# Earlier reload of the residual tiles and earlier preparation of the second norm's film weights in the attention blocks of a graph network kernel

A Trainium2 kernel in raw Bass, reviewed for correctness before it was run.

## The reference

~~~python
import numpy as np
import jax
import jax.numpy as jnp
def _softmax(x, axis=-1):
    return jax.nn.softmax(x, axis=axis)
def _gelu(x):
    return jax.nn.gelu(x, approximate=True)
def _silu(x):
    return jax.nn.silu(x)
def _sigmoid(x):
    return jax.nn.sigmoid(x)
def _layernorm(x, axis=-1, eps=1e-05):
    m = jnp.mean(x, axis=axis, keepdims=True)
    v = jnp.var(x, axis=axis, keepdims=True)
    return (x - m) / jnp.sqrt(v + eps)
def _scatter_add(tgt, idx, src, axis=0):
    return tgt.at[idx].add(src)
def _segment_sum(src, seg, n):
    return jax.ops.segment_sum(src, seg, n)
kernel_name = 'mk_gnn_resnorm_d2_gnn_r8_f70c3b'
def setup_inputs(seed: int=0):
    np.random.seed(seed)
    _w = jnp.asarray
    def _rec_inputs():
        import jax
        import jax.numpy as jnp
        _gk = jax.random.key(seed)
        x = -8.776e-05 + 1 * jax.random.normal(jax.random.fold_in(_gk, 1), (1250, 512), jnp.float32)
        _s = jax.random.randint(jax.random.fold_in(_gk, 2), (10000,), 0, 1250, jnp.int32)
        _d = jax.random.randint(jax.random.fold_in(_gk, 3), (10000,), 0, 1250, jnp.int32)
        _loop = jnp.arange(1250, dtype=jnp.int32)
        src = jnp.concatenate([_s, _d, _loop])
        dst = jnp.concatenate([_d, _s, _loop])
        _o = jnp.argsort(dst, stable=True)
        src = src[_o]
        dst = dst[_o]
        node_vec1 = jax.random.uniform(jax.random.fold_in(_gk, 13), (1250, 1), jnp.float32, 0.0, 0.999957)
        return (x, src, dst, node_vec1)
    x, src, dst, node_vec1 = _rec_inputs()
    def _L0_gnn_setup():
        import jax, jax.numpy as jnp
        import numpy as np
        N_NODES = 1250
        N_EDGES = 20000
        D_IN = 512
        D_HID = 1024
        key = jax.random.key(seed)
        ks = jax.random.split(key, 8)
        feat = jax.random.normal(ks[0], (N_NODES, D_IN), dtype=jnp.float32)
        W1 = jax.random.normal(ks[1], (D_IN, D_HID), dtype=jnp.float32) * (1.0 / np.sqrt(D_IN))
        b1 = jnp.zeros((D_HID,), dtype=jnp.float32)
        W2 = jax.random.normal(ks[2], (D_HID, D_IN), dtype=jnp.float32) * (1.0 / np.sqrt(D_HID))
        b2 = jnp.zeros((D_IN,), dtype=jnp.float32)
        eps = jnp.zeros((1,), dtype=jnp.float32)
        src = jax.random.randint(ks[3], (N_EDGES,), 0, N_NODES, dtype=jnp.int32)
        dst = jax.random.randint(ks[4], (N_EDGES,), 0, N_NODES, dtype=jnp.int32)
        return {'feat': feat, 'W1': W1, 'b1': b1, 'W2': W2, 'b2': b2, 'eps': eps, 'src': src, 'dst': dst}
    _L0_gnn_all = _L0_gnn_setup()
    _L0_gnn_in = {k: v for k, v in _L0_gnn_all.items() if k in ('W1', 'b1', 'W2', 'b2', 'eps')}
    del _L0_gnn_all
    def _L1_gnn_setup():
        import jax, jax.numpy as jnp
        import numpy as np
        N_NODES = 40962
        LATENT_DIM = 512
        N_EDGES = 81924
        NUM_BLOCKS = 4
        NUM_HEADS = 4
        NUM_FREQ = 32
        BASE_PERIOD = 16
        NOISE_EMB_DIM = 16
        EPS = 1e-05
        def _cond_layer_norm(x, cond, sw, sb, bw, bb):
            mu = jnp.mean(x, axis=-1, keepdims=True)
            var = jnp.var(x, axis=-1, keepdims=True)
            xn = (x - mu) * jax.lax.rsqrt(var + EPS)
            scale = cond @ sw + sb
            bias = cond @ bw + bb
            return xn * (1.0 + scale) + bias
        def _sparse_attention(x, src, dst, wq, bq, wk, bk, wv, bv, wo, bo):
            N, D = x.shape
            H, Dh = (NUM_HEADS, D // NUM_HEADS)
            q = (x @ wq + bq).reshape(N, H, Dh) * Dh ** (-0.5)
            k = (x @ wk + bk).reshape(N, H, Dh)
            v = (x @ wv + bv).reshape(N, H, Dh)
            scores = jnp.einsum('ehd,ehd->eh', q[src], k[dst])
            smax = jax.ops.segment_max(scores, src, num_segments=N)
            ex = jnp.exp(scores - smax[src])
            denom = jax.ops.segment_sum(ex, src, num_segments=N)
            attn = ex / denom[src]
            out = jax.ops.segment_sum(attn[:, :, None] * v[dst], src, num_segments=N)
            return out.reshape(N, D) @ wo + bo
        def _forward(x, edge_index, noise_levels, f_w1, f_b1, f_w2, f_b2, s1_w, s1_b, b1_w, b1_b, wq, bq, wk, bk, wv, bv, wo, bo, s2_w, s2_b, b2_w, b2_b, m_w1, m_b1, m_w2, m_b2):
            src, dst = (edge_index[0], edge_index[1])
            freqs = jnp.arange(1, NUM_FREQ + 1, dtype=x.dtype) * (2.0 * np.pi / BASE_PERIOD)
            ph = noise_levels * freqs
            emb = jnp.concatenate([jnp.sin(ph), jnp.cos(ph)], axis=-1)
            cond = jax.nn.silu(emb @ f_w1 + f_b1) @ f_w2 + f_b2
            for i in range(NUM_BLOCKS):
                y = _cond_layer_norm(x, cond, s1_w[i], s1_b[i], b1_w[i], b1_b[i])
                y = _sparse_attention(y, src, dst, wq[i], bq[i], wk[i], bk[i], wv[i], bv[i], wo[i], bo[i])
                x = x + y
                y = _cond_layer_norm(x, cond, s2_w[i], s2_b[i], b2_w[i], b2_b[i])
                y = jax.nn.relu(y @ m_w1[i] + m_b1[i]) @ m_w2[i] + m_b2[i]
                x = x + y
            return x
        key = jax.random.key(seed)
        ks = jax.random.split(key, 20)
        def w(k, shape, s=0.02):
            return jax.random.normal(k, shape, dtype=jnp.float32) * s
        D, B, C = (LATENT_DIM, NUM_BLOCKS, NOISE_EMB_DIM)
        z = lambda *s: jnp.zeros(s, jnp.float32)
        return {'latent_mesh_nodes': jax.random.normal(ks[0], (N_NODES, D), dtype=jnp.float32), 'edge_index': jax.random.randint(ks[1], (2, N_EDGES), 0, N_NODES, dtype=jnp.int32), 'noise_levels': jax.random.uniform(ks[2], (N_NODES, 1), dtype=jnp.float32), 'f_w1': w(ks[3], (2 * NUM_FREQ, C)), 'f_b1': z(C), 'f_w2': w(ks[4], (C, C)), 'f_b2': z(C), 's1_w': w(ks[5], (B, C, D)), 's1_b': z(B, D), 'b1_w': w(ks[6], (B, C, D)), 'b1_b': z(B, D), 'wq': w(ks[7], (B, D, D)), 'bq': z(B, D), 'wk': w(ks[8], (B, D, D)), 'bk': z(B, D), 'wv': w(ks[9], (B, D, D)), 'bv': z(B, D), 'wo': w(ks[10], (B, D, D)), 'bo': z(B, D), 's2_w': w(ks[11], (B, C, D)), 's2_b': z(B, D), 'b2_w': w(ks[12], (B, C, D)), 'b2_b': z(B, D), 'm_w1': w(ks[13], (B, D, D)), 'm_b1': z(B, D), 'm_w2': w(ks[14], (B, D, D)), 'm_b2': z(B, D)}
    _L1_gnn_all = _L1_gnn_setup()
    _L1_gnn_in = {k: v for k, v in _L1_gnn_all.items() if k in ('f_w1', 'f_b1', 'f_w2', 'f_b2', 's1_w', 's1_b', 'b1_w', 'b1_b', 'wq', 'bq', 'wk', 'bk', 'wv', 'bv', 'wo', 'bo', 's2_w', 's2_b', 'b2_w', 'b2_b', 'm_w1', 'm_b1', 'm_w2', 'm_b2')}
    del _L1_gnn_all
    return {'x': x, 'src': src, 'dst': dst, 'node_vec1': node_vec1, 'L0_gnn_W1': _L0_gnn_in['W1'], 'L0_gnn_b1': _L0_gnn_in['b1'], 'L0_gnn_W2': _L0_gnn_in['W2'], 'L0_gnn_b2': _L0_gnn_in['b2'], 'L0_gnn_eps': _L0_gnn_in['eps'], 'L1_gnn_f_w1': _L1_gnn_in['f_w1'], 'L1_gnn_f_b1': _L1_gnn_in['f_b1'], 'L1_gnn_f_w2': _L1_gnn_in['f_w2'], 'L1_gnn_f_b2': _L1_gnn_in['f_b2'], 'L1_gnn_s1_w': _L1_gnn_in['s1_w'], 'L1_gnn_s1_b': _L1_gnn_in['s1_b'], 'L1_gnn_b1_w': _L1_gnn_in['b1_w'], 'L1_gnn_b1_b': _L1_gnn_in['b1_b'], 'L1_gnn_wq': _L1_gnn_in['wq'], 'L1_gnn_bq': _L1_gnn_in['bq'], 'L1_gnn_wk': _L1_gnn_in['wk'], 'L1_gnn_bk': _L1_gnn_in['bk'], 'L1_gnn_wv': _L1_gnn_in['wv'], 'L1_gnn_bv': _L1_gnn_in['bv'], 'L1_gnn_wo': _L1_gnn_in['wo'], 'L1_gnn_bo': _L1_gnn_in['bo'], 'L1_gnn_s2_w': _L1_gnn_in['s2_w'], 'L1_gnn_s2_b': _L1_gnn_in['s2_b'], 'L1_gnn_b2_w': _L1_gnn_in['b2_w'], 'L1_gnn_b2_b': _L1_gnn_in['b2_b'], 'L1_gnn_m_w1': _L1_gnn_in['m_w1'], 'L1_gnn_m_b1': _L1_gnn_in['m_b1'], 'L1_gnn_m_w2': _L1_gnn_in['m_w2'], 'L1_gnn_m_b2': _L1_gnn_in['m_b2']}
def reference(x, src, dst, node_vec1, L0_gnn_W1, L0_gnn_b1, L0_gnn_W2, L0_gnn_b2, L0_gnn_eps, L1_gnn_f_w1, L1_gnn_f_b1, L1_gnn_f_w2, L1_gnn_f_b2, L1_gnn_s1_w, L1_gnn_s1_b, L1_gnn_b1_w, L1_gnn_b1_b, L1_gnn_wq, L1_gnn_bq, L1_gnn_wk, L1_gnn_bk, L1_gnn_wv, L1_gnn_bv, L1_gnn_wo, L1_gnn_bo, L1_gnn_s2_w, L1_gnn_s2_b, L1_gnn_b2_w, L1_gnn_b2_b, L1_gnn_m_w1, L1_gnn_m_b1, L1_gnn_m_w2, L1_gnn_m_b2):
    import jax
    import jax.numpy as jnp
    def _L0_gnn_ref(feat, W1, b1, W2, b2, eps, src, dst):
        import jax, jax.numpy as jnp
        import numpy as np
        N_NODES = 1250
        N_EDGES = 20000
        D_IN = 512
        D_HID = 1024
        msgs = feat[src]
        neigh = jax.ops.segment_sum(msgs, dst, num_segments=feat.shape[0])
        rst = (1.0 + eps[0]) * feat + neigh
        h = jnp.maximum(rst @ W1 + b1, 0.0)
        h = h @ W2 + b2
        return h + feat
    def _L1_gnn_ref(latent_mesh_nodes, edge_index, noise_levels, f_w1, f_b1, f_w2, f_b2, s1_w, s1_b, b1_w, b1_b, wq, bq, wk, bk, wv, bv, wo, bo, s2_w, s2_b, b2_w, b2_b, m_w1, m_b1, m_w2, m_b2):
        import jax, jax.numpy as jnp
        import numpy as np
        N_NODES = 40962
        LATENT_DIM = 512
        N_EDGES = 81924
        NUM_BLOCKS = 4
        NUM_HEADS = 4
        NUM_FREQ = 32
        BASE_PERIOD = 16
        NOISE_EMB_DIM = 16
        EPS = 1e-05
        def _cond_layer_norm(x, cond, sw, sb, bw, bb):
            mu = jnp.mean(x, axis=-1, keepdims=True)
            var = jnp.var(x, axis=-1, keepdims=True)
            xn = (x - mu) * jax.lax.rsqrt(var + EPS)
            scale = cond @ sw + sb
            bias = cond @ bw + bb
            return xn * (1.0 + scale) + bias
        def _sparse_attention(x, src, dst, wq, bq, wk, bk, wv, bv, wo, bo):
            N, D = x.shape
            H, Dh = (NUM_HEADS, D // NUM_HEADS)
            q = (x @ wq + bq).reshape(N, H, Dh) * Dh ** (-0.5)
            k = (x @ wk + bk).reshape(N, H, Dh)
            v = (x @ wv + bv).reshape(N, H, Dh)
            scores = jnp.einsum('ehd,ehd->eh', q[src], k[dst])
            smax = jax.ops.segment_max(scores, src, num_segments=N)
            ex = jnp.exp(scores - smax[src])
            denom = jax.ops.segment_sum(ex, src, num_segments=N)
            attn = ex / denom[src]
            out = jax.ops.segment_sum(attn[:, :, None] * v[dst], src, num_segments=N)
            return out.reshape(N, D) @ wo + bo
        def _forward(x, edge_index, noise_levels, f_w1, f_b1, f_w2, f_b2, s1_w, s1_b, b1_w, b1_b, wq, bq, wk, bk, wv, bv, wo, bo, s2_w, s2_b, b2_w, b2_b, m_w1, m_b1, m_w2, m_b2):
            src, dst = (edge_index[0], edge_index[1])
            freqs = jnp.arange(1, NUM_FREQ + 1, dtype=x.dtype) * (2.0 * np.pi / BASE_PERIOD)
            ph = noise_levels * freqs
            emb = jnp.concatenate([jnp.sin(ph), jnp.cos(ph)], axis=-1)
            cond = jax.nn.silu(emb @ f_w1 + f_b1) @ f_w2 + f_b2
            for i in range(NUM_BLOCKS):
                y = _cond_layer_norm(x, cond, s1_w[i], s1_b[i], b1_w[i], b1_b[i])
                y = _sparse_attention(y, src, dst, wq[i], bq[i], wk[i], bk[i], wv[i], bv[i], wo[i], bo[i])
                x = x + y
                y = _cond_layer_norm(x, cond, s2_w[i], s2_b[i], b2_w[i], b2_b[i])
                y = jax.nn.relu(y @ m_w1[i] + m_b1[i]) @ m_w2[i] + m_b2[i]
                x = x + y
            return x
        return _forward(latent_mesh_nodes, edge_index, noise_levels, f_w1, f_b1, f_w2, f_b2, s1_w, s1_b, b1_w, b1_b, wq, bq, wk, bk, wv, bv, wo, bo, s2_w, s2_b, b2_w, b2_b, m_w1, m_b1, m_w2, m_b2)
    edge_index = jnp.stack([src, dst])
    x = _layernorm(x + _L0_gnn_ref(x, L0_gnn_W1, L0_gnn_b1, L0_gnn_W2, L0_gnn_b2, L0_gnn_eps, src, dst), axis=-1)
    x = _layernorm(x + _L1_gnn_ref(x, edge_index, node_vec1, L1_gnn_f_w1, L1_gnn_f_b1, L1_gnn_f_w2, L1_gnn_f_b2, L1_gnn_s1_w, L1_gnn_s1_b, L1_gnn_b1_w, L1_gnn_b1_b, L1_gnn_wq, L1_gnn_bq, L1_gnn_wk, L1_gnn_bk, L1_gnn_wv, L1_gnn_bv, L1_gnn_wo, L1_gnn_bo, L1_gnn_s2_w, L1_gnn_s2_b, L1_gnn_b2_w, L1_gnn_b2_b, L1_gnn_m_w1, L1_gnn_m_b1, L1_gnn_m_w2, L1_gnn_m_b2), axis=-1)
    return x
_drawn_inputs = setup_inputs
def setup_inputs(seed=0):
    import zlib
    import numpy as np
    out = dict(_drawn_inputs(seed))
    spreads = {'L0_gnn_b1': (0.0, 0.419),
     'L0_gnn_b2': (0.0, 0.287),
     'L1_gnn_f_b1': (0.0, 0.8),
     'L1_gnn_f_b2': (0.0, 0.8),
     'L1_gnn_s1_b': (0.0, 0.682),
     'L1_gnn_b1_b': (0.0, 0.39),
     'L1_gnn_bq': (0.0, 0.8),
     'L1_gnn_bk': (0.0, 0.8),
     'L1_gnn_bv': (0.0, 0.1),
     'L1_gnn_bo': (0.0, 0.1),
     'L1_gnn_s2_b': (0.0, 0.552),
     'L1_gnn_b2_b': (0.0, 0.578),
     'L1_gnn_m_b1': (0.0, 0.1),
     'L1_gnn_m_b2': (0.0, 0.1)}
    factors = {'node_vec1': 8.0,
     'L1_gnn_f_w1': 8.0,
     'L1_gnn_f_w2': 8.0,
     'L1_gnn_s1_w': 8.0,
     'L1_gnn_b1_w': 8.0,
     'L1_gnn_wq': 7.564,
     'L1_gnn_wk': 7.442,
     'L1_gnn_s2_w': 8.0,
     'L1_gnn_b2_w': 8.0}
    for name, (base, spread) in spreads.items():
        noise = np.random.default_rng([zlib.crc32(name.encode()), seed]).standard_normal(out[name].shape)
        drawn = base * np.exp(spread * noise) if base else spread * noise
        out[name] = jnp.asarray(drawn.astype(out[name].dtype))
    for name, factor in factors.items():
        out[name] = (out[name] * factor).astype(out[name].dtype)
    return out
~~~

## The kernel before

This version passed the check below.

Parts that the change does not touch are left out, as marked.

~~~python
from contextlib import ExitStack
import numpy as np
import concourse.bass as bass
from concourse import mybir
ALU = mybir.AluOpType
ACT = mybir.ActivationFunctionType
AX = mybir.AxisListType
F32 = mybir.dt.float32
F32R = mybir.dt.float32r
BF16 = mybir.dt.bfloat16
F16 = mybir.dt.float16
I32 = mybir.dt.int32
P = 128
N = 1250
D = 512
E = 21250
H1 = 1024
L = 4
H = 4
KD = D // P
NT = -(-N // P)
NP = NT * P
ET = 125
NE = E // ET
HOT = 4
NEP = 2 * NE + 4
NOTHING = -1e30
LOWEST = -1e29
EPS = 1e-5
BANK = 512
ROUND = 12582912.0
TWO_PI = (6.28125, 0.0019353071693331003, 1.0253131677018246e-11)
GROUPS = [(0, 512), (512, 512), (1024, N - 1024)]
TILES_OF = [range(0, 4), range(4, 8), range(8, NT)]
NG = NT // 2
QUARTERS = 4
QUARTER = NP // QUARTERS
PIECE = QUARTER // QUARTERS
UNITS = [(g, h, s) for g in range(NG) for h in range(H) for s in range(2)]
def rows(t):
    return min(P, N - t * P)
ON_SCALAR = ("XT", "H", "M1", "T", "K")
ON_VECTOR = ("NB", "C1", "C2", "Y", "WO", "FS", "FB", "T", "M2", "Q", "K", "V")
STEPS = ("W", "OS", "QP", "N0", "SIN", "EXP", "AV", "S0", "W2", "HS")
MASK_PLACE = (0, 1, 2, 3, 0, 2, 3, 0, 2, 3)
HALVES = (range(0, NT // 2), range(NT // 2, NT))
# ... lines 47 to 64 left out
def turned_and_dense(product, dense, weights):
    jobs = []
    for i in range(NT + 1):
        if i < NT:
            jobs.append((product, i, 0))
        if i >= 1:
            jobs += [("FS", i - 1, 0), ("FB", i - 1, 0)]
        if 4 <= i < 4 + KD:
            jobs.append(("W", weights, i - 4))
        if i >= 3:
            jobs.append(("T", i - 3, 0))
        if product == "Y" and i < NT:
            jobs.append(("N0", i, 0))
    jobs += [(dense, m, 0) for m in range(KD)]
# ... lines 79 to 128 left out
def gnn_kernel(nc, x_in, src, dst, noise, W1, b1, W2, b2, eps0, f_w1, f_b1, f_w2, f_b2, s1_w, s1_b,
               b1_w, b1_b, wq, bq, wk, bk, wv, bv, wo, bo, s2_w, s2_b, b2_w, b2_b, m_w1, m_b1,
               m_w2, m_b2, out):
    l0 = Counts(l0_jobs(), first=6)
    qkv0 = Counts(qkv_jobs("Y"), l0)
    wo_m1 = Counts(wo_m1_jobs())
    m2_qkv = Counts(qkv_jobs("M2"), wo_m1)
    m2_last = Counts(m2_last_jobs(), wo_m1)
    start, per = qkv0.end, m2_qkv.end
    for counted in (qkv0, m2_qkv):
        assert all(counted.bank["V", t, 0] > 2 for t in range(NT - 3, NT))
    U = len(UNITS)
    GH = NG * H
# ... lines 142 to 152 left out
    W_IN_BLOCK = {"WO": 3, "M1": 4, "M2": 5, "Q": 6, "K": 7, "V": 8}
# ... lines 154 to 162 left out
    x_spill = nc.dram_tensor("x_spill", (NT * P, D), F32, kind="Internal").ap()
    rec_dram = nc.dram_tensor("rec_dram", (4, 2 * P), F32, kind="Internal").ap()
    x_first = nc.dram_tensor("x_first", (NT * P, D), F32, kind="Internal").ap()
    mask_dram = nc.dram_tensor("mask_dram", (NT, P, NP), F32, kind="Internal").ap()
    with ExitStack() as ctx:
        def sb(name, shape, dt=F32):
            return ctx.enter_context(nc.sbuf_tensor(name, shape, dt))
        def sem(name):
            return ctx.enter_context(nc.semaphore(name))
# ... lines 172 to 177 left out
        ve = sb("ve", [P, NT])
        half = sb("half", [P, 1])
        minus_one = sb("minus_one", [P, 1])
        small = sb("small", [P, 2, 4])
# ... lines 182 to 189 left out
        SLAB = [("x", 20480), ("v_low", 5120), ("cond", 5024), ("q", 20480), ("kh", 40960), ("v", 20480), ("yp", 40960), ("q_parts", 4096),
# ... lines 191 to 221 left out
        def masked_of(u):
            n = u % 2
            return masked_s[0:rows(n + 2 * UNITS[u][0]), n, 0:N] if u else s_first[:, 0:N]
        def turn_bank(half, R):
            return ps_flat[:, (3 + 2 * half) * BANK:(3 + 2 * half) * BANK + NT // 2 * P].rearrange("p (t r) -> p t r", r=P)[:, :, 0:R]
        def sums(gh, wd):
            return ps[:, 7, gh % 2 * 2 * P:gh % 2 * 2 * P + wd]
        def turned_places(gh, half):
            first = HALVES[half][0]
            return slice(first + half * (gh % 2) * (NT // 2), first + half * (gh % 2) * (NT // 2) + NT // 2)
        y = at("y", 0, "y", [P, 3, D])
        film = at("film", 0, "film", [96, 2 * D], F32R)
# ... lines 234 to 279 left out
        ps = ctx.enter_context(nc.psum_tensor("ps", [P, 8, BANK], F32))
# ... lines 281 to 304 left out
        mask_in = [sem(f"mask_in_{n}") for n in range(4)]
        padded = sem("padding_cleared")
        w_in = [sem("w_in_first"), sem("w_in_second")]
        w_high, w_ready = sem("w_high"), sem("w_ready")
        bqk_in, mb1_in, film_in = sem("bq_bk_in"), sem("m_b1_in"), sem("film_in")
        bv_in, bo_in, mb2_in = sem("bv_in"), sem("bo_in"), sem("m_b2_in")
        film_hi, film_ready = sem("film_high"), sem("film_ready")
        q_high, q_ready = sem("q_high"), sem("q_ready")
        o_high, o_ready = sem("o_high"), sem("o_ready")
        h_high, h_ready = sem("h_high"), sem("h_ready")
        scored, masked, negm_s, exp_done = sem("scored"), sem("masked"), sem("neg_max"), sem("exp_done")
        den_s, rec_ready, rec_turned, scaled = sem("denominator"), sem("reciprocal"), sem("reciprocal_turned"), sem("head_scaled")
        rec_clear = sem("reciprocals_cleared")
        rec_saved = [sem(f"reciprocal_saved_{n}") for n in range(2)]
        rep_in = [sem(f"reciprocal_spread_{n}") for n in range(4)]
        v_high, v_ready = sem("v_high"), sem("v_ready")
        x_spilled, x_back = sem("x_spilled"), [sem(f"x_back_{t}") for t in range(NT)]
        turned, p_high, p_ready, summed, head_out = sem("turned"), sem("weights_high"), sem("weights_ready"), sem("summed"), sem("head_out")
        x1_saved, x1_in, x1_late, added, y_out, out_s = sem("x1_saved"), sem("x1_in"), sem("x1_late"), sem("x1_added"), sem("y_out"), sem("out_written")
        passed = sem("passed_waits")
        block = ctx.enter_context(nc.Block())
        def quarter(n):
            return n * QUARTER, min(QUARTER, N - n * QUARTER)
        EXACT = 4096
        CONSTS = 12
        QUADS_AT, BEFORE_AT = 2 ** 8, 2 ** 14
        TILES_DONE = 13
        FIRST_LOAD, LATER_LOADS = range(0, 4, 4), range(4, NT, 4)
        def load_edge_tiles(engine, loads):
            found = []
            for j in loads:
                n = min(4, NT - j)
                _, packed = nc.values_load_multi_w_load_instructions(table[0:1, j:j + n], engines=(engine,), min_val=0,
                                                                     max_val=2 ** 24 - 1)
                found += packed
# ... lines 340 to 346 left out
        def _(sp):
# ... lines 348 to 362 left out
            def load_row(n, b, i, s_):
                sp.dma_start(row_bias[:, n, :], b[bass.ds(i, 1)].broadcast_to([P, D])).then_inc(s_, 16)
            def load_film(i, sw, sb_, bw, bb):
                for c, (wt, bt) in enumerate(((sw, sb_), (bw, bb))):
                    for r in range(3):
# ... lines 368 to 378 left out
            for n in range(QUARTERS):
                for half in range(2):
                    sp.dma_start(f_first[32 * n:32 * n + 32, half, 16 * n:16 * n + 16],
                                 f_w1[32 * half:32 * half + 32]).then_inc(small_in, 16)
                sp.dma_start(f_second[16 * n:16 * n + 16, n, :], f_w2[:, :]).then_inc(small_in, 16)
                sp.dma_start(f_bias[16 * n:16 * n + 16, 0:1], f_b1.rearrange("(p o) -> p o", o=1)).then_inc(small_in, 16)
# ... lines 385 to 392 left out
            sp.wait_ge(padded, 2)
            load_film(0, s1_w, s1_b, b1_w, b1_b)
            sp.wait_ge(made, l0.made["NB", KD - 1, 2])
            load_x(x_again)
            sp.dma_start(w2_l0[:], W2.rearrange("(k p) n -> p k n", p=P)).then_inc(w2_in, 16)
            sp.wait_ge(made, l0.end[0])
            load_w("Q", wq, 0)
            sp.wait_ge(l0_twice, 2 * NT)
            load_row(2, m_b2, 0, mb2_in)
            for t in range(NT):
                sp.wait_ge(l0_ready, t + 1)
                sp.dma_start(x_first[t * P:t * P + rows(t)], x[0:rows(t), t, :]).then_inc(x1_saved, 16)
            load_w("K", wk, 0)
            def load_mask(t):
                sp.dma_start(masks[MASK_PLACE[t]][:], mask_dram[t]).then_inc(mask_in[MASK_PLACE[t]], 16)
            def spill_x(i):
                for t in range(NT):
                    sp.wait_ge(biased, i * 2 * NT + t + 1)
                    sp.dma_start(x_spill[t * P:t * P + rows(t)], x[0:rows(t), t, :]).then_inc(x_spilled, 16)
            def reload_x(t):
                sp.dma_start(x[0:rows(t), t, :], x_spill[t * P:t * P + rows(t)]).then_inc(x_back[t], 16)
            def attention_loads(jl, c, i):
                sp.wait_ge(made, c.made + jl.made["Q", KD - 1, 2])
                load_w("V", wv, i)
                load_mask(0)
                sp.wait_ge(made, c.made + jl.made["K", KD - 1, 2])
                load_w("WO", wo, i)
                load_mask(1)
            spill_x(0)
            attention_loads(qkv0, zero_now, 0)
            def save_reciprocals(gh, i):
                sp.wait_ge(rec_turned, i * GH + gh + 1)
                for k in range(2):
                    sp.dma_start(rec_dram[gh % 4, k * P:(k + 1) * P].rearrange("(b r) -> b r", r=32),
                                 rec_rows[k:P:32, gh % 4, :]).then_inc(rec_saved[gh % 2], 16)
            def spread_reciprocals(gh, i):
                wd = rows(2 * (gh // H)) + rows(2 * (gh // H) + 1)
                sp.wait_ge(rec_saved[gh % 2], (i * (GH // 2) + gh // 2 + 1) * 32)
                sp.dma_start(rep[:, gh % 4, 0:wd], rec_dram[gh % 4:gh % 4 + 1, 0:wd].broadcast_to([P, wd])).then_inc(rep_in[gh % 4], 16)
            def block_loads(c, more):
                i = c.block
                sp.wait_ge(film_ready, 2 * i + 1)
                load_film(i, s2_w, s2_b, b2_w, b2_b)
                sp.wait_ge(made, c.made)
                for t in range(2, 4):
                    load_mask(t)
                for gh in range(GH):
                    save_reciprocals(gh, i)
                    if gh >= 1:
                        spread_reciprocals(gh - 1, i)
                    if gh == 0:
                        reload_x(0)
                        reload_x(1)
                    for t in range(4, NT):
                        old = max(n for n in range(t) if MASK_PLACE[n] == MASK_PLACE[t])
                        last_use = UNITS.index((old // 2, H - 1, old % 2))
                        if (last_use - 1) // 2 == gh:
                            sp.wait_ge(masked, i * U + last_use + 1)
                            load_mask(t)
                sp.wait_ge(turned, i * U + U)
                load_w("M1", m_w1, i)
                spread_reciprocals(GH - 1, i)
                sp.wait_ge(head_out, i * GH + GH)
                for t in range(2, NT):
                    reload_x(t)
                if more:
                    sp.wait_ge(scaled, i * GH + GH)
                    sp.wait_ge(biased, i * 2 * NT + NT)
                    load_row(0, bv, i + 1, bv_in)
                    load_row(1, bo, i + 1, bo_in)
                    load_col(0, bq, i + 1, bqk_in)
                    load_col(1, bk, i + 1, bqk_in)
                    sp.wait_ge(film_ready, 2 * i + 2)
                    load_film(i + 1, s1_w, s1_b, b1_w, b1_b)
                sp.wait_ge(made, c.made + wo_m1.made["WO", NT - 1, 0])
                load_w("M2", m_w2, i)
                if more:
                    sp.wait_ge(made, c.made + wo_m1.made["M1", KD - 1, 2])
                    load_w("Q", wq, i + 1)
                    sp.wait_ge(biased, i * 2 * NT + 2 * NT)
                    sp.wait_ge(h_ready, (i + 1) * 3 * KD)
                    load_row(2, m_b2, i + 1, mb2_in)
                    load_col(2, m_b1, i + 1, mb1_in)
                    sp.wait_ge(made, c.made + m2_qkv.made["M2", NT - 1, 0])
                    load_w("K", wk, i + 1)
                    spill_x(i + 1)
                    attention_loads(m2_qkv, c, i + 1)
            for i in range(L - 1):
                block_loads(now(i), True)
            block_loads(last, False)
            sp.wait_ge(x1_saved, 16 * NT)
            for t in (*range(2, NT), 0, 1):
                if t == 2:
                    sp.wait_ge(summed, L * GH)
                elif t == 0:
                    sp.wait_ge(h_ready, L * 3 * KD)
# ... lines 489 to 494 left out
        def _(pool):
            nc.gpsimd.memset(ident[:], 0.0).then_inc(consts, 1)
            nc.gpsimd.memset(half[:], -0.5).then_inc(consts, 1)
            nc.gpsimd.memset(edge[:, 0, :], -1.0).then_inc(consts, 1)
            nc.gpsimd.memset(edge[:, 1, :], -1.0).then_inc(consts, 1)
# ... lines 500 to 524 left out
            def rstd_of(t, n):
                R = rows(t)
# ... lines 527 to 529 left out
                pool.wait_ge(ve_s, n + 1)
                nc.gpsimd.tensor_tensor(rstd[0:R, t:t + 1], ve[0:R, t:t + 1], half[0:R, :], ALU.pow).then_inc(rstd_ready, 1)
            def split_film(n):
                pool.wait_ge(film_in, (n + 1) * 12 * 16)
                pool.sem_inc(passed)
                nc.gpsimd.tensor_copy(film[:], film_raw[:]).then_inc(film_hi, 1)
                pool.wait_ge(film_hi, n + 1)
                nc.gpsimd.tensor_tensor(film[64:96, :], film_raw[64:96, :], film[64:96, :].bitcast(F32),
                                        ALU.subtract).then_inc(film_ready, 1)
                pool.wait_ge(film_ready, n + 1)
            nc.gpsimd.memset(film_raw[:], 0.0).then_inc(padded, 1)
            pool.wait_ge(padded, 1)
# ... lines 542 to 564 left out
            for t in range(NT):
                xt = x[0:rows(t), t, :]
                nc.gpsimd.tensor_tensor(xt, xt, xt, ALU.add).then_inc(l0_twice, 1)
                pool.wait_ge(l0_twice, 2 * t + 1)
                nc.gpsimd.tensor_tensor(xt, xt, row_bias[0:rows(t), 2, :], ALU.add).then_inc(l0_twice, 1)
            split_film(0)
            for t in range(NT):
                rstd_of(t, y_stats(t))
                rstd_of(t, n0_stats(t))
            def add_bias(t, jl, c, row):
                R = rows(t)
                pool.wait_ge(dve_out, c.dve + jl.dve_out["FS", t, 0])
                nc.gpsimd.tensor_tensor(x[0:R, t, :], x[0:R, t, :], row_bias[0:R, row, :], ALU.add).then_inc(biased, 1)
            pool.wait_ge(x1_saved, 16 * NT)
            pool.wait_ge(bo_in, 16)
            for t in range(NT):
                add_bias(t, qkv0, zero_now, 1)
            def q_part(gh, i):
                g, h = gh // H, gh % H
                wd = rows(2 * g) + rows(2 * g + 1)
                pool.wait_ge(q_high, i * GH + gh + 1)
                nc.gpsimd.tensor_tensor(q_parts[:, gh % 2, 1, 0:wd], q[:, h, g * 2 * P:g * 2 * P + wd],
                                        q_parts[:, gh % 2, 0, 0:wd].bitcast(F32), ALU.subtract).then_inc(q_ready, 1)
            def reciprocal(u, i):
                gh, k = u // 2, u % 2
                R = rows(2 * (gh // H) + k)
                pool.wait_ge(exp_done, i * U + u + 1)
                pool.sem_inc(passed)
                nc.gpsimd.tensor_scalar(small[0:R, k, 3:4], small[0:R, k, 2:3], 0.5, None, ALU.max).then_inc(den_s, 1)
                pool.wait_ge(den_s, i * U + u + 1)
                nc.gpsimd.tensor_tensor(rec[0:R, gh % 2, k:k + 1], small[0:R, k, 3:4], minus_one[0:R, :],
                                        ALU.pow).then_inc(rec_ready, 1)
            def scale_head_output(gh, i):
                g, h = gh // H, gh % H
                wd = rows(2 * g) + rows(2 * g + 1)
                pool.wait_ge(head_out, i * GH + gh + 1)
                pool.wait_ge(rep_in[gh % 4], (i * (GH // 4) + gh // 4 + 1) * 16)
                outputs = q[:, h, g * 2 * P:g * 2 * P + wd]
                nc.gpsimd.tensor_tensor(outputs, outputs, rep[:, gh % 4, 0:wd], ALU.mult).then_inc(scaled, 1)
            def split_head_outputs(t, i):
                tile = slice(t * P, t * P + rows(t))
                pool.wait_ge(o_high, i * NT + t + 1)
                nc.gpsimd.tensor_tensor(kh[:, 1, :, tile], q[:, :, tile], kh[:, 0, :, tile].bitcast(F32),
                                        ALU.subtract).then_inc(o_ready, 1)
            def pool_block(c, more):
                i = c.block
                pool.wait_ge(made, c.made)
                split_film(2 * i + 1)
                pool.sem_inc(passed)
                nc.gpsimd.memset(rec[:], 0.0).then_inc(rec_clear, 1)
                pool.wait_ge(rec_clear, i + 1)
                for gh in range(GH - 1):
                    for u in (2 * gh, 2 * gh + 1):
                        reciprocal(u, i)
                    if gh + 2 < GH:
                        q_part(gh + 2, i)
                    if gh >= 3:
                        scale_head_output(gh - 3, i)
                reciprocal(U - 2, i)
                scale_head_output(GH - 4, i)
                pool.wait_ge(mb2_in, i * 16 + 16)
                split_head_outputs(0, i)
                split_head_outputs(1, i)
                scale_head_output(GH - 3, i)
                reciprocal(U - 1, i)
                for t in range(NT + 1):
                    if t == 3:
                        scale_head_output(GH - 2, i)
                        scale_head_output(GH - 1, i)
                    if t + 2 < NT:
                        split_head_outputs(t + 2, i)
                    if t < NT:
                        rstd_of(t, (2 * i + 2) * NT + t)
                    if t >= 1:
                        add_bias(t - 1, wo_m1, c, 2)
                if more:
                    pool.wait_ge(made, c.made + wo_m1.made["FB", NT - 1, 0])
                    split_film(2 * i + 2)
                    pool.wait_ge(bo_in, i * 16 + 32)
                    for t in range(NT + 1):
                        if t < NT:
                            rstd_of(t, (2 * i + 3) * NT + t)
                        if t >= 1:
                            add_bias(t - 1, m2_qkv, c, 1)
                    for gh in range(2):
                        q_part(gh, i + 1)
            for gh in range(2):
                q_part(gh, 0)
            for i in range(L - 1):
                pool_block(now(i), True)
            pool_block(last, False)
            for t in (*range(2, NT), 0, 1):
                R = rows(t)
                if t == 2:
                    pool.wait_ge(x1_in, 16 * (NT - 2))
                elif t == 0:
                    pool.wait_ge(x1_late, 32)
                pool.wait_ge(biased, 2 * L * NT)
                nc.gpsimd.tensor_tensor(x[0:R, t, :], x[0:R, t, :], x1[0:R, t, :], ALU.add).then_inc(added, 1)
            for t in range(NT):
                rstd_of(t, (2 * L + 1) * NT + t)
        @block.scalar
        def _(act):
            def turned_x(t):
                R = rows(t)
# ... lines 670 to 713 left out
            def hidden_high(t):
                R = rows(t)
# ... lines 716 to 773 left out
            def split_head_outputs(t, i):
                R = rows(t)
                act.wait_ge(scaled, i * GH + (t // 2 + 1) * H)
                nc.scalar.copy(kh[:, 0, :, t * P:t * P + R], q[:, :, t * P:t * P + R]).then_inc(o_high, 1)
            def exp(u, i):
                g, h, k = UNITS[u]
                R = rows(2 * g + k)
# ... lines 781 to 787 left out
            def products(jl, c, norm):
                for kind, a, b in jl.jobs:
                    if kind == "Y" and a + 2 < NT:
                        act.wait_ge(made, jl.made[kind, a, b])
                        hidden_high(a + 2)
# ... lines 793 to 797 left out
                    if kind == "QP":
                        q_part(a, c.block + 1, c.dve + jl.dve_out["Q", KD - 1, 2])
                    elif kind == "W" and b == 0:
                        p = w_place(a)
                        n = w_index(a, c.block)
                        act.wait_ge(w_in[p], w_loads(a, c.block) * 16)
                        nc.scalar.copy(w[:, p, 0, :, :], w_raw[:, p, 1, :, :]).then_inc(w_high, 1)
                    elif kind == "OS":
                        if a >= 2:
                            split_head_outputs(a, c.block)
                    elif kind in ON_SCALAR:
                        act.wait_ge(made, c.made + jl.made[kind, a, b])
                        bank = ps[:, jl.bank[kind, a, b], :]
                        if kind == "T":
                            R = rows(a)
# ... lines 813 to 831 left out
            def attention(c):
                i = c.block
                for u, (g, h, k) in enumerate(UNITS):
                    gh = u // 2
                    if k == 1 and gh + 2 < GH:
                        q_part(gh + 2, i)
                    if u == U - 2:
                        act.wait_ge(scored, i * U + U)
                        split_head_outputs(0, i)
                        split_head_outputs(1, i)
                    R = rows(2 * g + k)
                    act.wait_ge(turned, i * U + u + 1)
                    for half in range(2):
                        nc.scalar.copy(pT[:, 0, turned_places(gh, half), k * P:k * P + R], turn_bank(half, R)).then_inc(p_high, 1)
                    if u + 1 < U:
                        exp(u + 1, i)
                    if 0 <= u - U // 2 < KD:
                        p, k = w_place("WO"), u - U // 2
                        act.wait_ge(w_in[p], w_loads("WO", i) * 16)
                        nc.scalar.copy(w[:, p, 0, k, :], w_raw[:, p, 1, k, :]).then_inc(w_high, 1)
            products(qkv0, zero_now, 0)
            for i in range(L - 1):
                c = now(i)
                attention(c)
                products(wo_m1, c, 2 * i + 1)
                products(m2_qkv, c, 2 * i + 2)
            attention(last)
            products(wo_m1, last, 2 * L - 1)
        @block.vector
        def _(dve):
# ... lines 862 to 932 left out
            for t in range(NT):
                dve.wait_ge(x_high_done, t + 1)
                R = rows(t)
# ... lines 936 to 939 left out
            def stats_end(t, n):
                R = rows(t)
# ... lines 942 to 985 left out
            def hidden_low(t):
                R = rows(t)
# ... lines 988 to 1000 left out
            for kind, a, b in l0.jobs:
                if kind not in ON_VECTOR:
                    continue
                if kind == "NB" and b * KD + a < NT:
                    mask_tile(b * KD + a)
                c0, cn = GROUPS[b] if kind == "NB" else quarter(a)
# ... lines 1007 to 1033 left out
            def v_low_part(t, i):
                dve.wait_ge(v_high, i * NT + t + 1)
                R = rows(t)
# ... lines 1037 to 1042 left out
            def weights_low(u, i):
                gh, k = u // 2, u % 2
                R = rows(2 * (gh // H) + k)
                for half in range(2):
                    places = turned_places(gh, half)
                    dve.wait_ge(p_high, (i * U + u) * 2 + half + 1)
                    nc.vector.tensor_tensor(pT[:, 1, places, k * P:k * P + R], turn_bank(half, R),
                                            pT[:, 0, places, k * P:k * P + R].bitcast(F32), ALU.subtract).then_inc(p_ready, 1)
            def mask(u, i):
                g, h, k = UNITS[u]
                t = 2 * g + k
                R = rows(t)
# ... lines 1055 to 1067 left out
            def head_output(gh, i):
                g, h = gh // H, gh % H
                wd = rows(2 * g) + rows(2 * g + 1)
                dve.wait_ge(summed, i * GH + gh + 1)
                nc.vector.tensor_copy(q[:, h, g * 2 * P:g * 2 * P + wd], sums(gh, wd)).then_inc(head_out, 1)
            def products(jl, c, norm):
                before = (norm + 1) * NT
                for kind, a, b in jl.jobs:
                    R = rows(a) if kind in ("Y", "N0", "T", "V", "WO", "M2") else P
# ... lines 1077 to 1087 left out
                    if kind == "AV":
                        head_output(GH - 1, c.block)
                        continue
                    if kind == "S0":
# ... lines 1092 to 1111 left out
                    if kind == "FS":
                        norm_tile(jl, c, before + a if jl is not qkv0 else n0_stats(a), a,
                                  None if jl is qkv0 or a == NT - 1 else before + a + 1)
                        continue
                    if kind == "FB":
                        continue
                    dve.wait_ge(made, c.made + jl.made[kind, a, b])
# ... lines 1119 to 1153 left out
                    else:
# ... lines 1155 to 1160 left out
                        nc.vector.tensor_tensor(x[0:R, a, :], bank[0:R, :], x[0:R, a, :], ALU.add).then_inc(dve_out, 1)
                        if jl is not m2_last and a >= 1:
                            continue
                        dve.wait_ge(dve_out, mine)
                        stats(a, (2 * c.block + 2 + second) * NT + a)
                        if jl is m2_last and a >= 1:
                            last_norm(a - 1)
            def last_norm(t):
                R = rows(t)
# ... lines 1170 to 1172 left out
            def norm_tile(jl, c, n, a, n_next):
                R = rows(a)
# ... lines 1175 to 1178 left out
                nc.vector.scalar_tensor_tensor(y[0:R, a % 3, :], x[0:R, a, :], mv[0:R, a, 0:1],
                                               ps[0:R, jl.bank["FS", a, 0], :], ALU.subtract, ALU.mult).then_inc(dve_out, 1)
                if n_next is not None:
                    dve.wait_ge(dve_out, c.dve + jl.dve_out["FS", a, 0] - 1)
                    stats_begin(a + 1)
                dve.wait_ge(dve_out, c.dve + jl.dve_out["FS", a, 0])
                dve.wait_ge(made, c.made + jl.made["FB", a, 0])
                nc.vector.scalar_tensor_tensor(y[0:R, a % 3, :], y[0:R, a % 3, :], rstd[0:R, a:a + 1],
                                               ps[0:R, jl.bank["FB", a, 0], :], ALU.mult, ALU.add).then_inc(dve_out, 1)
                if n_next is not None:
                    stats_end(a + 1, n_next)
            def attention(c):
                i = c.block
                for u, (g, h, k) in enumerate(UNITS):
                    R = rows(2 * g + k)
                    if u + 1 < U:
                        mask(u + 1, i)
                    if u == 0:
                        v_low_part(NT - 1, i)
                    if k == 1 and u >= 2:
                        head_output(u // 2 - 1, i)
                    weights_low(u, i)
                    if k == 1:
                        turn_reciprocals(u // 2, i)
                    if 1 <= u - U // 2 <= KD:
                        p, kk = w_place("WO"), u - U // 2 - 1
                        dve.wait_ge(w_high, w_parts("WO", i) - KD + 1 + kk)
                        nc.vector.tensor_tensor(w[:, p, 1, kk, :], w_raw[:, p, 1, kk, :], w[:, p, 0, kk, :].bitcast(F32),
                                                ALU.subtract).then_inc(w_ready, 1)
            products(qkv0, zero_now, 0)
            for i in range(L - 1):
                c = now(i)
                attention(c)
                products(wo_m1, c, 2 * i + 1)
                products(m2_qkv, c, 2 * i + 2)
            attention(last)
            products(wo_m1, last, 2 * L - 1)
# ... lines 1216 to 1218 left out
        def _(pe):
# ... lines 1220 to 1239 left out
            def turn_x(t):
                R = rows(t)
# ... lines 1242 to 1256 left out
            def count_block(j, place, quads, before):
# ... lines 1258 to 1260 left out
                def quad(q, first):
                    n = q * HOT
                    for m in range(HOT):
# ... lines 1264 to 1266 left out
                        for i in range(NT):
                            c0 = place * 3 * BANK + i * P
                            mine = mm(ps_flat[:, c0:c0 + P], hot[0:ET, m, i * P:(i + 1) * P], hot[0:ET, m, NP:NP + P],
                                      start=first and m == 0 and i % 4 == 0, stop=True, skip_group_check=True)
                        mine.then_inc(hot_used, 1)
                quad(before, True)
# ... lines 1273 to 1287 left out
            def neighbour_sums(left, right):
                for kind, a, b in l0.jobs:
                    if kind == "NB":
# ... lines 1291 to 1294 left out
                        for n in range(2):
                            for k in range(NT):
                                R = rows(k)
                                if n == 1 and (a, b) == (0, 0):
                                    pe.wait_ge(x_split, k + 1)
                                mine = mm(bank[:, 0:cn], left[n](R, k)[:, a * P:(a + 1) * P], right(counts[0:R, k, c0:c0 + cn]),
                                          start=(n == 0 and k == 0), stop=(n == 1 and k == NT - 1))
                        mine.then_inc(made, 1)
            with pe.If(most_quads <= EXACT // (HOT * ET)):
# ... lines 1304 to 1307 left out
            PARTS = ((1, 0), (0, 1), (0, 0))
            def three_passes(to, left, right, first=True, final=True):
                for n, (a, b) in enumerate(PARTS):
                    mine = mm(to, left(a), right(b), start=first and n == 0, stop=final and n == 2)
                return mine
            for kind, a, b in l0.jobs:
# ... lines 1314 to 1336 left out
            def scores(u, i):
                g, h, k = UNITS[u]
                R = rows(2 * g + k)
                gh = u // 2
                if k == 0:
                    pe.wait_ge(q_ready, i * GH + gh + 1)
                if u >= 1:
                    pe.wait_ge(masked, i * U + u)
# ... lines 1345 to 1348 left out
            def weigh(gh, part, i):
                g, h = gh // H, gh % H
                wd = rows(2 * g) + rows(2 * g + 1)
                weights = (i * U + 2 * gh + 1) * 2 + part + 1
                pe.wait_ge(p_high, weights)
                if part == 0:
                    if gh == 0:
                        pe.wait_ge(v_ready, i * NT + NT)
                    if gh >= 1:
                        pe.wait_ge(head_out, i * GH + gh)
                place = turned_places(gh, part).start - HALVES[part][0]
                for n, (a, b) in enumerate(((1, 0), (0, 0), (0, 1))):
                    if b == 1:
                        pe.wait_ge(p_ready, weights)
                    for t in HALVES[part]:
                        left = (v, v_low)[a][0:rows(t), t, h * P:(h + 1) * P]
                        mine = mm(sums(gh, wd), left, pT[0:rows(t), b, place + t, 0:wd], start=(n == 0 and t == 0),
                                  stop=(n == 2 and t == NT - 1))
                if part == 1:
                    mine.then_inc(summed, 1)
            def products(jl, c, norm):
                for kind, a, b in jl.jobs:
                    if kind == "AV":
                        for part in range(2):
                            weigh(GH - 1, part, c.block)
                    if kind == "S0":
                        pe.wait_ge(dve_out, c.dve + jl.dve_out["V", NT - 4, 0])
                        scores(0, c.block + 1)
                    if kind in STEPS or (kind, a) == ("WO", 0):
                        continue
                    if kind == "WO" and a == 2:
                        pe.wait_ge(head_out, c.block * GH + GH)
                    bank = bank_of(jl, (kind, a, b), c)
                    if kind in ("FS", "FB"):
                        R = rows(a)
                        if a == 0 and kind == "FS":
                            pe.wait_ge(film_ready, norm + 1)
                            if jl is qkv0:
                                pe.wait_ge(cond_dve, 7)
                        c0 = 0 if kind == "FS" else D
                        mine = mm(bank[0:R, :], cond[:, a * P:a * P + R], film[:, c0:c0 + D], start=True, stop=True)
                    elif kind == "Y":
                        R = rows(a)
# ... lines 1392 to 1398 left out
                    elif kind == "T":
                        R = rows(a)
                        pe.wait_ge(dve_out, c.dve + jl.dve_out["FB", a, 0])
                        for k in range(KD):
                            mine = nc.tensor.transpose(bank[:, k * P:k * P + R], y[0:R, a % 3, k * P:(k + 1) * P],
                                                       ident[0:R, 0:R])
                    elif kind in ("Q", "K", "M1"):
                        c0, cn = GROUPS[b]
                        p = w_place(kind)
                        if (a, b) == (0, 0):
                            pe.wait_ge(w_ready, w_parts(kind, c.block))
                        if a == 0 and kind != "K":
                            pe.wait_ge(dve_out, c.dve + jl.dve_out["T", TILES_OF[b][-1], 0])
                        for k in range(KD):
# ... lines 1413 to 1417 left out
            def tile_product(kind, a, bank, c):
                R = rows(a)
# ... lines 1420 to 1431 left out
            def attention(c):
                i = c.block
                for u, (g, h, k) in enumerate(UNITS):
                    R = rows(2 * g + k)
# ... lines 1436 to 1444 left out
                    pe.wait_ge(exp_done, i * U + u + 1)
                    for half, tiles in enumerate(HALVES):
                        turn = turn_bank(half, R)
                        if u >= 1:
                            pe.wait_ge(p_ready, (i * U + u - 1) * 2 + half + 1)
                        for t in tiles:
                            if u:
# ... lines 1452 to 1455 left out
                    mine.then_inc(turned, 1)
            products(qkv0, zero_now, 0)
            for i in range(L - 1):
                c = now(i)
                attention(c)
                products(wo_m1, c, 2 * i + 1)
                products(m2_qkv, c, 2 * i + 2)
            attention(last)
            products(wo_m1, last, 2 * L - 1)
            products(m2_last, last, 2 * L)
_INS = ['x', 'src', 'dst', 'node_vec1', 'L0_gnn_W1', 'L0_gnn_b1', 'L0_gnn_W2', 'L0_gnn_b2', 'L0_gnn_eps',
# ... lines 1467 to 1470 left out
def kernel(**inputs):
# ... lines 1472 to 1477 left out
    for name in _INS:
        a = _np.ascontiguousarray(inputs[name])
        arrays[f"in_{name}_dram"] = a
        args.append(nc.dram_tensor(f"in_{name}_dram", a.shape, _mybir.dt.from_np(a.dtype), kind="ExternalInput").ap())
    args.append(nc.dram_tensor("out_dram", (N, D), F32, kind="ExternalOutput").ap())
# ... lines 1483 to 1486 left out
~~~

## The change

The change takes work off the critical path around each attention phase. The second norm's film weights are loaded and split during the Q/K/V products, as soon as the first norm's last FB product has released `film`. The residual tiles that share memory with `v_low` come back in two parts, each as soon as the last head's `v_low` pass over that half is done, signalled by a new semaphore `low_used`. The last V tile's low part and the last two head scalings also move to places where the engines have slack.

~~~diff
--- before.py
+++ after.py
@@ -318,8 +318,9 @@
         rec_saved = [sem(f"reciprocal_saved_{n}") for n in range(2)]
         rep_in = [sem(f"reciprocal_spread_{n}") for n in range(4)]
         v_high, v_ready = sem("v_high"), sem("v_ready")
         x_spilled, x_back = sem("x_spilled"), [sem(f"x_back_{t}") for t in range(NT)]
+        low_used = sem("v_low_used")
         turned, p_high, p_ready, summed, head_out = sem("turned"), sem("weights_high"), sem("weights_ready"), sem("summed"), sem("head_out")
         x1_saved, x1_in, x1_late, added, y_out, out_s = sem("x1_saved"), sem("x1_in"), sem("x1_late"), sem("x1_added"), sem("y_out"), sem("out_written")
         passed = sem("passed_waits")
         block = ctx.enter_context(nc.Block())
@@ -411,8 +412,10 @@
                     sp.dma_start(x_spill[t * P:t * P + rows(t)], x[0:rows(t), t, :]).then_inc(x_spilled, 16)
             def reload_x(t):
                 sp.dma_start(x[0:rows(t), t, :], x_spill[t * P:t * P + rows(t)]).then_inc(x_back[t], 16)
             def attention_loads(jl, c, i):
+                sp.wait_ge(film_ready, 2 * i + 1)
+                load_film(i, s2_w, s2_b, b2_w, b2_b)
                 sp.wait_ge(made, c.made + jl.made["Q", KD - 1, 2])
                 load_w("V", wv, i)
                 load_mask(0)
                 sp.wait_ge(made, c.made + jl.made["K", KD - 1, 2])
@@ -430,10 +433,8 @@
                 sp.wait_ge(rec_saved[gh % 2], (i * (GH // 2) + gh // 2 + 1) * 32)
                 sp.dma_start(rep[:, gh % 4, 0:wd], rec_dram[gh % 4:gh % 4 + 1, 0:wd].broadcast_to([P, wd])).then_inc(rep_in[gh % 4], 16)
             def block_loads(c, more):
                 i = c.block
-                sp.wait_ge(film_ready, 2 * i + 1)
-                load_film(i, s2_w, s2_b, b2_w, b2_b)
                 sp.wait_ge(made, c.made)
                 for t in range(2, 4):
                     load_mask(t)
                 for gh in range(GH):
@@ -450,12 +451,14 @@
                             sp.wait_ge(masked, i * U + last_use + 1)
                             load_mask(t)
                 sp.wait_ge(turned, i * U + U)
                 load_w("M1", m_w1, i)
-                spread_reciprocals(GH - 1, i)
-                sp.wait_ge(head_out, i * GH + GH)
-                for t in range(2, NT):
-                    reload_x(t)
+                for half in range(2):
+                    if half == 1:
+                        spread_reciprocals(GH - 1, i)
+                    sp.wait_ge(low_used, 2 * i + half + 1)
+                    for t in (range(2, 7), range(7, NT))[half]:
+                        reload_x(t)
                 if more:
                     sp.wait_ge(scaled, i * GH + GH)
                     sp.wait_ge(biased, i * 2 * NT + NT)
                     load_row(0, bv, i + 1, bv_in)
@@ -578,8 +581,10 @@
             pool.wait_ge(x1_saved, 16 * NT)
             pool.wait_ge(bo_in, 16)
             for t in range(NT):
                 add_bias(t, qkv0, zero_now, 1)
+            pool.wait_ge(made, qkv0.made["FB", NT - 1, 0])
+            split_film(1)
             def q_part(gh, i):
                 g, h = gh // H, gh % H
                 wd = rows(2 * g) + rows(2 * g + 1)
                 pool.wait_ge(q_high, i * GH + gh + 1)
@@ -608,9 +613,8 @@
                                         ALU.subtract).then_inc(o_ready, 1)
             def pool_block(c, more):
                 i = c.block
                 pool.wait_ge(made, c.made)
-                split_film(2 * i + 1)
                 pool.sem_inc(passed)
                 nc.gpsimd.memset(rec[:], 0.0).then_inc(rec_clear, 1)
                 pool.wait_ge(rec_clear, i + 1)
                 for gh in range(GH - 1):
@@ -627,13 +631,13 @@
                 split_head_outputs(1, i)
                 scale_head_output(GH - 3, i)
                 reciprocal(U - 1, i)
                 for t in range(NT + 1):
-                    if t == 3:
+                    if t + 2 < NT:
+                        split_head_outputs(t + 2, i)
+                    if t == 2:
                         scale_head_output(GH - 2, i)
                         scale_head_output(GH - 1, i)
-                    if t + 2 < NT:
-                        split_head_outputs(t + 2, i)
                     if t < NT:
                         rstd_of(t, (2 * i + 2) * NT + t)
                     if t >= 1:
                         add_bias(t - 1, wo_m1, c, 2)
@@ -645,8 +649,10 @@
                         if t < NT:
                             rstd_of(t, (2 * i + 3) * NT + t)
                         if t >= 1:
                             add_bias(t - 1, m2_qkv, c, 1)
+                    pool.wait_ge(made, c.made + m2_qkv.made["FB", NT - 1, 0])
+                    split_film(2 * i + 3)
                     for gh in range(2):
                         q_part(gh, i + 1)
             for gh in range(2):
                 q_part(gh, 0)
@@ -1192,9 +1198,9 @@
                 for u, (g, h, k) in enumerate(UNITS):
                     R = rows(2 * g + k)
                     if u + 1 < U:
                         mask(u + 1, i)
-                    if u == 0:
+                    if u == 1:
                         v_low_part(NT - 1, i)
                     if k == 1 and u >= 2:
                         head_output(u // 2 - 1, i)
                     weights_low(u, i)
@@ -1363,8 +1369,10 @@
                     for t in HALVES[part]:
                         left = (v, v_low)[a][0:rows(t), t, h * P:(h + 1) * P]
                         mine = mm(sums(gh, wd), left, pT[0:rows(t), b, place + t, 0:wd], start=(n == 0 and t == 0),
                                   stop=(n == 2 and t == NT - 1))
+                    if gh == GH - 1 and a == 1:
+                        mine.then_inc(low_used, 1)
                 if part == 1:
                     mine.then_inc(summed, 1)
             def products(jl, c, norm):
                 for kind, a, b in jl.jobs:
~~~

## The check

The check is the build for the chip, then a run in the instruction-level simulator with its race detector on. The run must end, and the outputs must be finite and agree with the reference within bounds. The ways it can end:

A. it passes
B. a data race: two accesses to the same memory (SBUF, PSUM or DRAM) that nothing orders, a PSUM bank conflict among them
C. a semaphore race: a wait that different increments can meet, or an increment or clear that is not ordered with a wait and can change what the wait sees
D. deadlock or hang: instructions wait on each other for ever, whether the build finds the cycle, the simulator stops, or the run times out
E. NaN or inf turns up in an output or on the way
F. wrong values: finite, but they differ from the reference by more than the check allows
G. a read of memory that was never written or still holds another tile's data, or an access out of bounds
H. the build refuses the kernel: no space, an operand or instruction that the hardware rules do not allow, or a check of the builder such as low-precision accumulation
I. the chip stops the program with an error

## The review, before the run

**Reload of x over v_low (least trusted).** The old gate was `head_out`; the new one is `low_used`.
- The slab gives x 20480 bytes and then 5120 more. Ten `v_low` tiles of 2048 bytes fit if `v_low` starts 5120 bytes into x. That also leaves room for `s_first` (1280 × 4 = 5120) at the front.
- On that layout x tile j overlaps `v_low` tiles j−3 and j−2. Tiles 2..6 end at byte 14336 and touch only `v_low` 0..4, which is `HALVES[0]`. `v_low` 5 starts at 15360.
- Tiles 7..9 touch `v_low` 4..7. A start of 4096 would also satisfy `range(2, 7)`.
- The placement line is not shown, so this part is inferred.

**What low_used covers.**
- Pass n=0 is `(1, 0)`, the only one with a=1, so the increment sits on the last `v_low` matmul of each part of head GH−1. The Trainium skill's PSUM page says matmuls complete in program order, so earlier heads are covered.
- There are two increments per block, and the waits are 2i+1 and 2i+2. The last block ends at 8 of 8. Only PE increments it, and no matmul carries both `low_used` and `summed`.
- DVE's `v_low` writes reach PE by `v_ready`, and use of `s_first` by `exp_done`. The spill should reach PE through DVE's writes over x, though that wait is not shown. Later SP loads still wait on `scaled` or `made`.

**SP order.** `spread_reciprocals(GH - 1, i)` now follows the first `low_used` wait. Part 0 of `weigh(GH-1)` needs `p_high` of unit 39 and `head_out` of head 18. Neither needs that spread, so there is no cycle.

**Film.**
- `film` and `film_raw` are single buffers. The load order is unchanged: s1[0], s2[0], s1[1], and so on.
- `attention_loads` waits `film_ready, 2 * i + 1`, so split 2i has finished reading `film_raw`.
- Splits run 0, 1, then 2i+2 and 2i+3 for i = 0..2: eight in all, matching norms 0..7 and PE's `film_ready, norm + 1`.
- Each moved split waits for `made[... "FB", NT - 1, 0]` of the norm still reading `film`, which is its last reader.
- Pool blocks on `film_in` before `q_part`. SP reaches that load after `spill_x`, which needs only `biased` increments that Pool has already made. The load precedes SP's waits on Q and K, so this closes without a cycle.
- `film_raw` relies on rows zeroed once, so it is unlikely to be shared with another buffer.

**v_low_part(NT-1) at u == 1.**
- It now follows `mask(2)` and precedes `weights_low(1)`. The first `weigh` needs `p_high` of unit 1 and later `p_ready` of unit 1, which already came after `mask(2)` on DVE. Its `v_ready` wait therefore adds no new cycle.
- `mask(2)` first writes `masked_s[0]`. The placement lines are not shown, but V's values before the split should not lie there.
- No other visible line waits on `v_ready`; PE's attention has hidden lines.

**Pool tail.** The two `scale_head_output` calls now precede `rstd_of(2)` and `add_bias(1)`. They need `head_out` from job AV and the last spread. AV comes before WO 2, because PE waits for all `head_out` there. Neither input needs `rstd_of(2)`. `split_head_outputs(4)` still comes first, and its tile needs only 12 scaled heads.

**Rest.** `rep` slot 3 is reused only after head 15's scaling, by the unchanged Pool order. `rec` is still cleared after `made, c.made`. No PSUM bank, shape, dtype or arithmetic changes. One more semaphore should fit.

Chances: A 86, B 5, C 1, D 4, E 0.5, F 2, G 0.5, H 0.5, I 0.5.
Forecast: A

## The result

The version passed the check. It also gave the right result on a Trainium2 chip.

## An earlier try

An earlier version of this change failed with a data race:

~~~text
RaceCondition: Single-core race (core 0)
WRITE(rec_69) without proper synchronization with prior op READ(w_63) which is PE instruction #3204, but this WRITE is only synchronized with PE instructions through #3187.
Prior Instruction I-14808 :  PE Matmult out=[dt.float32@ps_set+512:[[4096, 128], [1, 512]]] in=[dt.float32r@w_63_set+6656:[[8192, 128], [1, 512]], dt.float32r@yT_56_set+1920:[[10240, 128], [1, 128]]] start_tensor_calc=False stop_tensor_calc=False tile_size=(128, 128) tile_position=(0, 0) 
Current Instruction I-1246 :  PL Memset out=[dt.float32@rec_69_set:[[64, 128], [1, 64]]] mode=Const constant=0  update:S[reciprocals_cleared]++1
~~~

From that version to this one:

~~~diff
--- before.py
+++ after.py
@@ -607,18 +607,19 @@
                 outputs = q[:, h, g * 2 * P:g * 2 * P + wd]
                 nc.gpsimd.tensor_tensor(outputs, outputs, rep[:, gh % 4, 0:wd], ALU.mult).then_inc(scaled, 1)
             def split_head_outputs(t, i):
                 tile = slice(t * P, t * P + rows(t))
                 pool.wait_ge(o_high, i * NT + t + 1)
                 nc.gpsimd.tensor_tensor(kh[:, 1, :, tile], q[:, :, tile], kh[:, 0, :, tile].bitcast(F32),
                                         ALU.subtract).then_inc(o_ready, 1)
             def pool_block(c, more):
                 i = c.block
+                pool.wait_ge(made, c.made)
                 pool.sem_inc(passed)
                 nc.gpsimd.memset(rec[:], 0.0).then_inc(rec_clear, 1)
                 pool.wait_ge(rec_clear, i + 1)
                 for gh in range(GH - 1):
                     for u in (2 * gh, 2 * gh + 1):
                         reciprocal(u, i)
                     if gh + 2 < GH:
                         q_part(gh + 2, i)
                     if gh >= 3:
~~~

## Which parts matter

Each of these was run through the same check:

- the change without its part at lines 415 to 435 (from `sp.wait_ge(made, c.made + jl.made["Q", KD - 1, 2])`) of the kernel before: passed the check
- the change without its part at lines 454 to 582 (from `spread_reciprocals(GH - 1, i)`) of the kernel before: deadlocked ("DeadlockException: Deadlock detected! / simulate(): machine quiescent with 23 timeline(s) still parked — deadlock: /   core 0 I-1543: parked on SemWait { wait: SyncWait { sync_type: semaphore, id: 125, ant_name: Some("mean_var_ready"), wait_mode: sem_ge_imm, wait_value: Some(22), wait_reg: None }, receive_overhead_ns: 8 }")

## Why

The pass rests partly on waits that stayed in place while the work around them moved, and partly on new ones (`low_used` and the waits on the last FB product).

**`rec` and the weights buffer.** The earlier try decides this one. The tool reported `WRITE(rec_69) without proper synchronization with prior op READ(w_63)`, so `rec` shares bytes with `w`. The offset 6656 is 4096 + 2048 + 512. By the indexing `w[:, p, 0, k, :]` that is place 1, low part, k = 1. In that try, `pool_block` began with the memset of `rec`, and the Pool was ordered only through PE instruction #3187, short of the read at #3204. The only repair was to put back `pool.wait_ge(made, c.made)`. It looks like a guard for the split that used to follow it, but it also holds the clear back until the products before attention have read `w`. The new wait on `made["FB", NT - 1, 0]` sits earlier in those products and could not stand in for it.

**Film splits.** `film` is one buffer. The splits are 0, 1, then 2i+2 and 2i+3 for i = 0..2, which makes eight, against PE's `pe.wait_ge(film_ready, norm + 1)` for norms 0..7. The run without lines 454 to 582 also lost `split_film(1)`, and it deadlocked at `mean_var_ready` 22.
- Take that semaphore to be `mv_ready`; its definition is left out. With NT = 10, 22 is the Pool's `rstd_of(1, 21)` in block 0. In Pool order this comes before the next split, `split_film(2)`.
- On DVE, statistics 21 are the `n_next` of `norm_tile` for tile 0, which needs PE's FS product of tile 0.
- On PE, that product comes after the wait for `film_ready` 2, and only split 0 had run.
- So the Pool waits for DVE, DVE for PE, and PE for a split that the Pool has not reached.

Dropping the wait on FB before a moved split would let the Pool overwrite `film` while PE still reads it (not run).

**Where the film load stands.** Without lines 415 to 435, the load stays at the head of `block_loads`, after SP's waits on Q and K. That passed, so the earlier load is not needed for correctness.

**Reload of `x` over `v_low`.** `low_used` rises on the last `v_low` matmul of each part of head GH−1. That is twice a block, against waits for 2i+1 and 2i+2. Matmuls complete in program order (the Trainium skill, PSUM page), so earlier heads are covered. If `v_low` starts 5120 bytes into `x`, tiles 2..6 end at byte 14336 and `v_low` tile 5 starts at 15360. Putting tile 7 in the first group would make it cover bytes 14336 to 16384 and touch that tile, which part 1 still reads (not run).

**Smaller moves.** `v_low_part(NT - 1, i)` at `u == 1` still comes before `weights_low(1, i)` on DVE, and PE still waits for `v_ready`. The two late head scalings still come before the split of tile 8, the first to need all twenty.

**Not settled.** No run isolates the reload, because its part was dropped together with the split. The `v_low` offset is inferred from sizes. The moves of `v_low_part` and of the scalings were not run apart from the whole. Nothing shown gives the time saved.

## On a chip

A simulator pass leaves open how the engines and DMAs interleave on silicon. Here the result states that the version was also right on a Trainium2 chip. Nothing shown says how many chip runs there were, so the ordering argument rests on the waits in the code and on the race detector.

## The review in hindsight

The forecast was right. Two of its steps carry most of the weight in the light of the runs. It counted "eight in all, matching norms 0..7"; the run that lost one split deadlocked. It also closed `rec` with "`rec` is still cleared after `made, c.made`", and the earlier try shows that this wait is what separates a pass from a race.

That second check was a single clause under "Rest" and did not say what the wait protects. The diff showed that `split_film(2 * i + 1)` had left the spot directly behind the wait, so asking what the wait still guards was open to a reader. That `rec` lies over `w` could not be read from the visible lines.

On the film, "The load precedes SP's waits on Q and K, so this closes without a cycle" is not a necessary reason. With the load after those waits, the kernel passed as well.

The place named as least trusted, the reload over `v_low`, held. Its argument was marked as inferred, and no run tests it alone.

## What to carry to other kernels

When work moves away from behind a wait, list everything else that followed that wait before deleting or moving it. In the earlier try the wait was gone; it had also protected a clear of memory shared with another buffer, and the race appeared there. When a step that raises a semaphore moves between loops, recount its increments over all trips, prologue included, because one missing increment stalled several engines in a ring.
